# A change to a kernel

A Trainium2 kernel in raw Bass. Each change is traced through the code before it is run; then its result is given, and at the end why.

## The inputs

The reference program's inputs, by name, type and shape:

~~~text
x: float32 [6250, 160]
src: int32 [100000]
dst: int32 [100000]
edge_attr_10: float32 [100000, 10]
edge_attr_12: float32 [100000, 12]
edge_attr_3: float32 [100000, 3]
edge_attr_4: float32 [100000, 4]
edge_attr_64: float32 [100000, 64]
edge_attr_8: float32 [100000, 8]
node_vec1: float32 [6250, 1]
node_vec1_n2: float32 [6250, 1]
node_vec1_n3: float32 [6250, 1]
L0_gnn_W_sc0: float32 [64, 64]
L0_gnn_W_sc1: float32 [32, 32]
L0_gnn_W_l1_0: float32 [64, 64]
L0_gnn_W_l1_1: float32 [32, 32]
L0_gnn_W_fc1: float32 [12, 100]
L0_gnn_W_fc2: float32 [100, 192]
L0_gnn_W_l2_0: float32 [96, 64]
L0_gnn_W_l2_1: float32 [96, 32]
L1_gnn_Ws_sc_a: float32 [64, 64]
L1_gnn_Wv_sc_a: float32 [32, 32]
L1_gnn_Ws_sc_c: float32 [64, 64]
L1_gnn_Wv_sc_c: float32 [32, 32]
L1_gnn_Ws_l1_a: float32 [64, 64]
L1_gnn_Wv_l1_a: float32 [32, 32]
L1_gnn_Ws_l1_c: float32 [64, 64]
L1_gnn_Wv_l1_c: float32 [32, 32]
L1_gnn_W_fc1: float32 [10, 100]
L1_gnn_W_fc2: float32 [100, 192]
L1_gnn_Ws_l2_a: float32 [96, 96]
L1_gnn_Wv_l2_a: float32 [96, 96]
L1_gnn_Ws_l2_c: float32 [96, 96]
L1_gnn_Wv_l2_c: float32 [96, 96]
L1_gnn_Ws_l3: float32 [96, 64]
L1_gnn_Wv_l3: float32 [96, 32]
L2_gnn_W_skip0: float32 [64, 96]
L2_gnn_W_skip1: float32 [32, 32]
L2_gnn_W_nl0: float32 [64, 64]
L2_gnn_W_nl1: float32 [32, 32]
L2_gnn_W_fc1: float32 [64, 64]
L2_gnn_W_fc2: float32 [64, 224]
L2_gnn_W_out_s: float32 [96, 96]
L2_gnn_W_out_v: float32 [128, 32]
L3_gnn_sc_w0: float32 [64, 64]
L3_gnn_sc_w1: float32 [32, 32]
L3_gnn_lin1_w0: float32 [64, 64]
L3_gnn_lin1_w1: float32 [32, 32]
L3_gnn_fc_w1: float32 [8, 64]
L3_gnn_fc_w2: float32 [64, 192]
L3_gnn_lin2_w0: float32 [96, 64]
L3_gnn_lin2_w1: float32 [96, 32]
L3_gnn_lin3_w: float32 [96, 1]
~~~

## The kernel

This version passes the check below. Parts that the changes do not touch are left out, as marked.

~~~python
from contextlib import ExitStack
import numpy as np
import concourse.bass as bass
from concourse import mybir
F32 = mybir.dt.float32
I32 = mybir.dt.int32
BF16 = mybir.dt.bfloat16
U16 = mybir.dt.uint16
ALU = mybir.AluOpType
ACT = mybir.ActivationFunctionType
N = 6250
E = 100000
D = 160
BN = 123
NB = 51
NPAD = BN * NB
LAST = N - (NB - 1) * BN
EC = 782
EPAD = 128 * EC
NOKEY = NPAD - 1
G = 4
GE = 128 * G
NG = 252
ROWS = EPAD + GE
RA, RB = 36, 72
CHA, CHB = 34, 16
NCHA = EC // CHA
SB0, SB1 = 102, 144
SBU = (2, 0, 2, 0)
NT0 = 49
SLOOP = NT0 * sum(SBU)
assert SB0 + 2 * SLOOP + 2 * SB1 == EC and EC % CHA == 0
BLK, LAG = 4, 10
ND, KT = 13, 3
NBK = -(-NB // BLK)
def chunks(c0, n):
    return [(c, min(CHB, c0 + n - c)) for c in range(c0, c0 + n, CHB)]
BCH = [chunks(0, SB0), chunks(SB0 + SLOOP, SB1), chunks(SB0 + 2 * SLOOP + SB1, SB1)]
BL0 = [SB0, SB0 + SLOOP + SB1]
MAGIC = 12582912.0
C_S, C_X = float(np.sin(np.pi / 8)), float(np.cos(np.pi / 8))
R3 = float(np.sqrt(3.0))
LAYERS = [
# ... lines 44 to 48 left out
YC, SRCC, LOCC = 30, 34, 35
SHC, DSTC, LOCB, POSC = 64, 69, 70, 71
_INS = [
# ... lines 52 to 60 left out
def program(nc, A, out):
    ctx = ExitStack()
    with ctx:
        def sb(name, shape, dt=F32):
            return ctx.enter_context(nc.sbuf_tensor(name, shape, dt))
        def sem(name):
            return ctx.enter_context(nc.semaphore(name))
        TA = nc.dram_tensor("TA", (ROWS, RA), F32).ap()
        TB = nc.dram_tensor("TB", (ROWS, RB), F32).ap()
        PB = nc.dram_tensor("PB", (EPAD, RB - 64), F32).ap()
        HT = nc.dram_tensor("HT", (NPAD, D), F32).ap()
        SC = nc.dram_tensor("SC", (NPAD, 192), F32).ap()
        X = sb("X", [BN, NB, D])
        ACC = sb("ACC", [128, NB * 4 * BN])
        WK = sb("WK", [128, 11736])
        NP = WK[:, 8704:11736]
        PS = ctx.enter_context(nc.psum_tensor("PS", [128, 4096], F32))
# ... lines 78 to 81 left out
        SA, SCC = sb("SA", [BN, NB]), sb("SCC", [BN, NB])
        STT = sb("STT", [BN, NB, 6])
        MV = sb("MV", [BN, NB, 2])
        VE, RS, NM = sb("VE", [BN, NB]), sb("RS", [BN, NB]), sb("NM", [BN, NB])
        ANG, KK, SN, CS = sb("ANG", [BN, NB]), sb("KK", [BN, NB]), sb("SN", [BN, NB]), sb("CS", [BN, NB])
        TI = [sb("TIA", [64, 256], I32), sb("TIB", [64, 256], I32)]
        BKO = [sb("BKOA", [128, 256]), sb("BKOB", [128, 256])]
        NIF = sb("NIF", [1, 1])
        NI = [sb("NIA", [1, 1], I32), sb("NIB", [1, 1], I32)]
        FLG = sb("FLG", [1, 1], I32)
        WS = [sb("WS0", [64, 128]), sb("WS1", [128, 128]), sb("WS2", [64, 160]), sb("WS3", [64, 128])]
        KV = [sb("KV0", [96, 192]), sb("KV1", [96, 2, 192]), sb("KV2", [96, 192]), sb("KV3", [96, 192])]
        F1 = [sb(f"F1_{l}", [p["kf"], p["hid"]]) for l, p in enumerate(LAYERS)]
        FB = [sb(f"FB{l}", [6 * p["kf"], p["hid"]], BF16) if l != 2 else None for l, p in enumerate(LAYERS)]
# ... lines 96 to 102 left out
        F2 = [sb(f"F2_{l}", [p["hid"], p["wn"]]) for l, p in enumerate(LAYERS)]
        OS = [ACC[0:96, 24000 + o:24000 + o + n] for o, n in ((0, 64), (64, 128), (192, 96), (288, 64))]
        OV = [ACC[0:p, 24352 + o:24352 + o + n] for o, n, p in ((0, 32, 96), (32, 64, 96), (96, 32, 128), (128, 32, 96))]
        OS[1], OV[1] = (t.rearrange("p (a n) -> p a n", a=2) for t in (OS[1], OV[1]))
        WO = [sb(f"WO{l}", [p["ch"], p["nch"], (160, 320, 192, 160)[l]]) for l, p in enumerate(LAYERS)]
        L3W = sb("L3W", [96, 1])
        ZERO = sb("ZERO", [128, 1])
        RSC = sb("RSC", [128, 2])
        def wk(a, n, p=128):
            return WK[0:p, a:a + n]
# ... lines 113 to 118 left out
        PX = ACC[:, 0:EC * (RB - 64)].rearrange("p (c f) -> p c f", f=RB - 64)
# ... lines 120 to 125 left out
        LT, ONE = NP[:, 0:128], NP[:, 128:256]
        CNT, INC, OFF = (NP[:, 256 + i * NB:256 + (i + 1) * NB] for i in range(3))
        CF = NP[:, 410:411]
        GI, CMP, BASF = NP[:, 640:896], NP[0:NB, 896:1152], NP[:, 1152:1408]
        GRP, DD, DDB, NGF = NP[0:NB, 411:412], NP[0:NB, 412:413], NP[0:NB, 1408:1536], NP[0:1, 413:414]
        ICC = NP[0:NB, 414:415]
        at = 0
        def take(n, p=128):
            nonlocal at
            v = WK[0:p, at:at + n]
            at += n
            return v
        TT = [take(G * RB) for _ in range(4)]
        GB = [take(G * D).rearrange("p (t f) -> p t f", t=G) for _ in range(2)]
        ET = [take(GE) for _ in range(2)]
        HH = [take(GE) for _ in range(2)]
        OH = [take(G * BN).rearrange("p (t f) -> p t f", t=G) for _ in range(2)]
        MS = [take(G * 480) for _ in range(2)]
# ... lines 144 to 152 left out
        XS = [twf[:, i * 144:(i + 1) * 144].bitcast(BF16).rearrange("p (t f) -> p t f", t=G) for i in range(4)]
        XR = twf[:, 576:624].rearrange("p (t f) -> p t f", t=G)
        SL = [tx.rearrange("p t c f -> p (t c f)")[:, u * RB:(u + 2) * RB] for u in range(4)]
# ... lines 156 to 158 left out
        EV = [NP[0:BN, 1408 + i * 352:1760 + i * 352] for i in range(2)]
        SK = [NP[0:BN, 2112 + i * 192:2304 + i * 192] for i in range(2)]
        OUTB = WK[0:BN, 0:NB * D].rearrange("p (j d) -> p j d", j=NB)
        SB = 10
        SK3 = [WK[0:BN, NB * D + i * SB * D:NB * D + (i + 1) * SB * D].rearrange("p (j d) -> p j d", j=SB) for i in range(2)]
        OO = [WK[0:BN, 2432 + i * 192:2624 + i * 192] for i in range(2)]
        SG = [WK[0:BN, 2816 + i * 96:2912 + i * 96] for i in range(2)]
        FP = [WK[0:BN, 3008 + i * 160:3168 + i * 160] for i in range(2)]
        hz = [WK[0:BN, 3328 + i * 320:3648 + i * 320] for i in range(2)]
        RW = [NP[0:96, 1856 + i * 96:1952 + i * 96] for i in range(4)]
        RWT = [NP[0:96, 2368 + i * 96:2464 + i * 96] for i in range(4)]
        RW3s, RW3v = NP[0:96, 2880:2944], NP[0:96, 2944:2976]
        def bank(i, n=512, p=128):
            return PS[0:p, i * 512:i * 512 + n]
# ... lines 173 to 179 left out
        nT, nR = [bank(4), bank(5)], [bank(6), bank(7)]
        s_key, s_x, s_ld, s_w, s_ws, s_sh = (sem(n) for n in ("s_key", "s_x", "s_ld", "s_w", "s_ws", "s_sh"))
        s_g, s_gm = sem("s_g"), sem("s_gm")
        s_d, s_a, s_p = sem("s_d"), sem("s_a"), sem("s_p")
        s_zf = sem("s_zf")
        s_cn, s_cp, s_pos, s_bk = sem("s_cn"), sem("s_cp"), sem("s_pos"), sem("s_bk")
        s_sq, s_sqd, s_shd = sem("s_sq"), sem("s_sqd"), sem("s_shd")
        s_fl, s_gc, s_gi, s_gd, s_gq, s_rk = (sem(n) for n in ("s_fl", "s_gc", "s_gi", "s_gd", "s_gq", "s_rk"))
        s_nx, s_tb, s_free, s_tab = sem("s_nx"), sem("s_tb"), sem("s_free"), sem("s_tab")
        s_stg, s_prep = [sem("s_stg0"), sem("s_stg1")], sem("s_prep")
        s_ra, s_rb = [sem("s_ra0"), sem("s_ra1")], [sem("s_rb0"), sem("s_rb1")]
        s_bl, s_bs = ([sem(f"{n}{i}") for i in range(4)] for n in ("s_bl", "s_bs"))
        s_px = sem("s_px")
        s_ve, s_sd, s_st = sem("s_ve"), sem("s_sd"), sem("s_st")
        s_h, s_tp, s_ht, s_po, s_ev, s_xn = (sem(n) for n in ("s_h", "s_tp", "s_ht", "s_po", "s_ev", "s_xn"))
        s_hd = [[sem(f"s_hd{l}{i}") for i in range(2)] for l in range(4)]
        s_oo, s_xo, s_wz, s_wo, s_pa, s_ox, s_tl = (sem(n) for n in ("s_oo", "s_xo", "s_wz", "s_wo", "s_pa", "s_ox", "s_tl"))
        s_sk = [[sem(f"s_sk{l}{i}") for i in range(2)] for l in (2, 3)]
        s_o, s_sg, s_hz = sem("s_o"), sem("s_sg"), sem("s_hz")
        s_an, s_sn = sem("s_an"), sem("s_sn")
        s_az, s_le, s_out = sem("s_az"), sem("s_le"), sem("s_out")
        s_go, s_pe, s_sp = sem("s_go"), sem("s_pe"), sem("s_sp")
        s_rt, s_rc, s_rp = sem("s_rt"), sem("s_rc"), sem("s_rp")
        class Edge:
            def __init__(self, l):
                self.L = [sem(f"e{l}_L{i}") for i in range(4)]
                self.G = [sem(f"e{l}_G{i}") for i in range(2)]
                self.T, self.E, self.F1, self.S, self.F2, self.M, self.A, self.V, self.D, self.N, self.X = (
                    sem(f"e{l}_{n}") for n in ("T", "E", "F1", "S", "F2", "M", "A", "V", "D", "N", "X"))
        EG = [Edge(l) for l in range(4)]
        block = ctx.enter_context(nc.Block())
        NKEYS = 2
        loads = []
        def kron(l, a, col, W):
            t = KV[l][:, a, :] if l == 1 else KV[l][:, :]
            for c in range(3):
                loads.append((t[32 * c:32 * c + 32, col + 32 * c:col + 32 * c + 32], W))
# ... lines 217 to 233 left out
        for l, n in enumerate(("L0_gnn_W_fc", "L1_gnn_W_fc", "L2_gnn_W_fc", "L3_gnn_fc_w")):
            loads += [(F1[l][:, :], w[n + "1"]), (F2[l][:, :], w[n + "2"])]
        loads += [(OS[0], w["L0_gnn_W_l2_0"]), (OV[0], w["L0_gnn_W_l2_1"]),
                  (OS[2], w["L2_gnn_W_out_s"]), (OV[2], w["L2_gnn_W_out_v"]),
# ... lines 238 to 240 left out
        for l, p in enumerate(LAYERS):
            ns = 96 if l == 2 else 64
            for a in range(2 if l == 1 else 1):
# ... lines 244 to 247 left out
                for f0, m, col, nn, src in blocks:
                    for k in range(p["nch"]):
                        x0, x1 = max(f0, k * p["ch"]), min(f0 + m, (k + 1) * p["ch"])
                        if x0 < x1:
                            places.append((WO[l][x0 - k * p["ch"]:x1 - k * p["ch"], k, col:col + nn],
                                           src[x0 - f0:x1 - f0, :]))
        def ended(lo, t):
            j = t - 1 if lo == 2 else t
            return j // BLK if 0 <= j < NB and (j % BLK == BLK - 1 or j == NB - 1) else None
        for l in (0, 1, 3):
            nf = LAYERS[l]["kf"]
            for i, k in enumerate((0, 1, 2, 0, 1, 0)):
                places.append((FB[l][nf * i:nf * (i + 1), :], FP3[l][k]))
        def htile(l, j):
            return slice(j * BN, (j + 1) * BN)
        @block.sync
        def _(eng):
# ... lines 265 to 291 left out
            def rows_b(t, c, m, sm):
                st = t[:, 0:m * RB].rearrange("p (c f) -> p c f", f=RB)
                eng.dma_start(st[:, :, 0:64], ev[:, c:c + m, :] if isinstance(c, int) else ev[:, bass.ds(c, m), :])\
                   .then_inc(sm, 16)
                eng.dma_start(st[:, :, 64:RB], pv[:, c:c + m, :] if isinstance(c, int) else pv[:, bass.ds(c, m), :])\
                   .then_inc(sm, 16)
# ... lines 298 to 305 left out
            def put(j):
                eng.wait_ge(s_xo, NB * 3 + j + 1)
                r = BN if j < NB - 1 else LAST
                eng.dma_start(out[j * BN:j * BN + r, :], X[0:r, j, :]).then_inc(s_out, 16)
            for l, p in enumerate(LAYERS):
                e, b = EG[l], 0 if p["t"] == "A" else 1
                R, T = (RA, TA) if b == 0 else (RB, TB)
# ... lines 313 to 320 left out
                def load(i, u):
                    eng.wait_ge(e.M, i * 4 + (u + 1))
                    eng.wait_ge(e.N, i * 4 + (u + 1))
                    r = eng.value_load(TI[b][32:33, bass.ds(i * 4 + (u + 1), 1)], min_val=0, max_val=EPAD)
                    eng.dma_start(TT[u][:, 0:G * R], T[bass.ds(r, GE), :].rearrange("(p t) f -> p (t f)", t=G))\
                       .then_inc(e.L[u], 16)
                if l < 2:
                    def slot(i, u):
                        if not isinstance(i, int) or l:
                            eng.wait_ge(s_bs[u], i * (16 * SBU[u]) + 16 * SBU[u] * NT0 * l)
                            eng.sem_inc(s_sp, 1)
                        rows_b(SL[u], i * sum(SBU) + (BL0[l] + sum(SBU[:u])), SBU[u], s_bl[u])
                    for u in range(4):
                        load(0, u)
                    eng.wait_ge(s_xn, NB * (l + 1))
                    for i in range(2):
                        eng.wait_ge(s_hd[l][i], 16 * (NB - NB // 2 if i == 0 else NB // 2))
                    for u in (0, 2):
                        slot(0, u)
                    with eng.Fori(1, NT0) as i:
                        for u in range(4):
                            load(i, u)
                            if SBU[u]:
                                slot(i, u)
                with eng.Fori(NT0 if l < 2 else 0, n + 1) as i:
                    for u in range(4):
                        load(i, u)
                for u in range(4):
                    eng.wait_ge(e.L[u], n * 16 + 16)
                eng.sem_inc(s_sp, 1)
                if l < 2:
                    eng.wait_ge(s_le, l + 1)
                    for c, m in BCH[l + 1]:
                        eng.wait_ge(s_free, k - 1)
                        rows_b(stageM[k % 2], c, m, s_stg[k % 2])
                        k += 1
# ... lines 357 to 360 left out
                if l == 3:
                    eng.sem_inc(s_tl, 1)
                    eng.wait_ge(s_le, 4)
                    for k in range(-(-NB // SB)):
                        if k >= 2:
                            for j in range((k - 2) * SB, (k - 1) * SB):
                                put(j)
                        m = min(SB, NB - k * SB)
                        eng.dma_start(SK3[k % 2][:, 0:m, :],
                                      SC[k * SB * BN:(k * SB + m) * BN, 0:160].rearrange("(j p) d -> p j d", p=BN))\
# ... lines 371 to 375 left out
        def _(eng):
# ... lines 377 to 402 left out
            def fill(st, sl):
                eng.tensor_copy(st[:, :, SRCC:SRCC + 1].bitcast(I32), keyB[:, sl].unsqueeze(2)).then_inc(s_prep, 1)
                eng.tensor_scalar(st[:, :, LOCC:LOCC + 1], keyA[:, sl].unsqueeze(2), 1.0, None, ALU.add).then_inc(s_prep, 1)
            def place(T, ps, st, sm):
                for q in range(st.shape[1]):
                    eng.indirect_dma_start(out=T[:, :], out_offset=bass.IndirectOffsetOnAxis(ap=ps(q), axis=0),
                                           in_=st[:, q, :], in_offset=None).then_inc(sm, 16)
# ... lines 410 to 413 left out
            for case in range(2):
                with eng.If_eq(flag.val, 0) if case == 0 else eng.If_ne(flag.val, 0):
                    if case == 1:
                        eng.wait_ge(s_pos, 1)
                    for k in range(NCHA):
# ... lines 419 to 427 left out
                        if k >= 1:
                            eng.wait_ge(s_ra[(k - 1) % 2], 16 * ((k - 1) // 2 + 1) * (1 if case == 0 else CHA))
                            eng.sem_inc(s_free, 1)
                    k = NCHA - 1
                    eng.wait_ge(s_ra[k % 2], 16 * (k // 2 + 1) * (1 if case == 0 else CHA))
                    eng.sem_inc(s_free, 1)
            eng.wait_ge(s_zf, 32)
            eng.sem_inc(s_tab, 1)
            k = NCHA
            cnt = [0, 0]
            stg_ = [16 * ((NCHA + 1) // 2), 16 * (NCHA // 2)]
            def move(cs, stg):
                nonlocal k
                for n, (c, m) in enumerate(cs):
                    stg_[k % 2] += 32
                    eng.wait_ge(s_stg[k % 2], stg_[k % 2])
                    st = stg[k % 2][:, 0:m * RB].rearrange("p (c f) -> p c f", f=RB)
                    place(TB, lambda q: st[:, q, POSC:POSC + 1].bitcast(I32), st, s_rb[k % 2])
                    cnt[k % 2] += 16 * m
                    if n >= 1:
                        eng.wait_ge(s_rb[(k - 1) % 2], cnt[(k - 1) % 2])
                        eng.sem_inc(s_free, 1)
                    k += 1
                eng.wait_ge(s_rb[(k - 1) % 2], cnt[(k - 1) % 2])
                eng.sem_inc(s_free, 1)
            move(BCH[0], stage)
            for l, p in enumerate(LAYERS):
# ... lines 455 to 457 left out
                    eng.wait_ge(s_bk, NKEYS)
                    eng.wait_ge(s_px, 16)
                    eng.memset(ACC[:, 0:NB * p["nch"] * BN], 0.0).then_inc(s_az, 1)
                elif l <= 2:
                    move(BCH[l], stageM)
                if l == 2:
                    for u in (0, 2):
                        eng.wait_ge(s_bs[u], 16 * SBU[u] * NT0 * 2)
                    eng.sem_inc(s_tab, 1)
                eng.wait_ge(s_bk, NKEYS)
                n = eng.value_load(NI[b][0:1, 0:1], min_val=NT0 + 1, max_val=NG // 4 - 1)
                m = 32 if l >= 2 else 16
                eng.wait_ge(s_hd[l][0], m * (NB - NB // 2))
                eng.wait_ge(s_hd[l][1], m * (NB // 2))
                def gather(i, u):
                    idx = TT[u][:, 0:G * R].rearrange("p (t f) -> p t f", t=G)
                    eng.wait_ge(e.L[u], i * 16 + 16)
                    eng.wait_ge(e.M, i * 4 + (u + 3))
                    eng.sem_inc(s_go, 1)
                    for t in range(G):
                        eng.indirect_dma_start(
                            out=GB[u % 2][:, t, :], out_offset=None, in_=HT[:, :],
                            in_offset=bass.IndirectOffsetOnAxis(ap=idx[:, t, vc:vc + 1].bitcast(I32), axis=0))\
                           .then_inc(e.G[u % 2], 16)
                def scatter(i, u):
                    r = SBU[u]
                    st = SL[u][:, 0:r * RB].rearrange("p (c f) -> p c f", f=RB)
                    eng.wait_ge(s_bl[u], i * 32 + (32 * NT0 * l + 32))
                    eng.sem_inc(s_go, 1)
                    place(TB, lambda q: st[:, q, POSC:POSC + 1].bitcast(I32), st, s_bs[u])
                if l < 2:
                    with eng.Fori(0, NT0) as i:
                        for u in range(4):
                            gather(i, u)
                            if SBU[u]:
                                scatter(i, u)
                with eng.Fori(NT0 if l < 2 else 0, n) as i:
                    for u in range(4):
                        gather(i, u)
        @block.tensor
        def _(eng):
            eng.wait_ge(s_gm, 2)
            eng.wait_ge(s_g, 11)
            eng.wait_ge(s_gm, 4)
            for b in range(NKEYS):
                eng.wait_ge(s_cn, b + 1)
# ... lines 504 to 515 left out
            for i in range(4):
                m = eng.transpose(psN[0][0:96, i * 96:(i + 1) * 96], RW[i], ident[0:96, 0:96])
            m.then_inc(s_rt, 1)
            eng.wait_ge(s_rc, 1)
            for a in range(2):
                eng.matmul(psN[1][0:96, a * 96:a * 96 + 64], RWT[a], RW3s, start=True, stop=True)
                m = eng.matmul(psN[1][0:96, a * 96 + 64:a * 96 + 96], RWT[2 + a], RW3v, start=True, stop=True)
            m.then_inc(s_rp, 1)
            def phase(lo, ln):
                def tnode(j):
                    base = ln * NB
                    if ln == 1:
                        eng.wait_ge(s_hz, j + 1)
                    else:
                        eng.wait_ge(s_h, base + j + 1)
                    if base + j >= 2:
                        eng.wait_ge(s_ht, base + j - 1)
                    o, i_ = nT[j % 2], ident[0:BN, 0:BN]
                    if ln == 1:
                        eng.transpose(o[:, 0:BN], hz[j % 2][:, 0:128], i_)
                        eng.transpose(o[0:96, 128:128 + BN], hz[j % 2][:, 128:224], i_)
                        m = eng.transpose(o[0:96, 256:256 + BN], hz[j % 2][:, 224:320], i_)
                    else:
                        eng.transpose(o[0:64, 0:BN], h[j % 4][:, 0:64], i_)
                        m = eng.transpose(o[0:96, 128:128 + BN], h[j % 4][:, 64:160], i_)
                    m.then_inc(s_tp, 1)
# ... lines 542 to 598 left out
            for l, p in enumerate(LAYERS):
# ... lines 600 to 603 left out
                R = RA if b == 0 else RB
# ... lines 605 to 608 left out
                def edge_t(i, u, d):
                    u2, c = (u + d) % 4, (u + d) // 4
                    ef = TT[u2][:, 0:G * R].rearrange("p (t f) -> p t f", t=G)
                    eng.wait_ge(e.L[u2], i * 16 + (16 * c + 16))
                    if not (isinstance(i, int) and i * 4 + u + d == 0):
                        eng.wait_ge(e.E, i * 4 + (u + d))
                    if l != 2:
                        if d == 3:
                            eng.wait_ge(e.D, i * (4 * ND) + (u + 1) * ND)
                        else:
                            eng.wait_ge(e.X, 1)
                    eng.sem_inc(s_pe, 1)
                    for t in range(G):
                        if l != 2:
                            m = eng.transpose(psTb[0:6 * kf_, t * 128:(t + 1) * 128], XS[u2][:, t, 0:6 * kf_], identb[:, :])
                            continue
                        m = eng.transpose(psT[0:kf_, t * 128:(t + 1) * 128], ef[:, t, p["c0"]:p["c0"] + kf_], ident[:, :])
                    m.then_inc(e.T, 1)
                def edge_f1(i, u, d):
                    q = (u + d) % 2
                    eng.wait_ge(e.E, i * 4 + (u + d + 1))
                    if not (isinstance(i, int) and i * 4 + u + d == 0):
                        eng.wait_ge(e.S, i * 4 + (u + d))
                    eng.sem_inc(s_pe, 1)
                    if l != 2:
                        m = eng.matmul(psH[0:hid, :], FB[l][:, :], ET[q].bitcast(BF16)[0:6 * kf_, 0:GE], start=True, stop=True)
                    else:
                        m = eng.matmul(psH[0:hid, :], F1[l][:, :], ET[q][0:kf_, :], start=True, stop=True)
                    m.then_inc(e.F1, 1)
                def edge_f2(i, u, d):
                    q = (u + d) % 2
                    eng.wait_ge(e.S, i * 4 + (u + d + 1))
                    eng.wait_ge(e.M, i * 4 + (u + d + 3))
                    for t in range(G):
                        m = eng.matmul(psW[q][:, t, 0:wn], HH[q][0:hid, t * 128:(t + 1) * 128], F2[l][:, :],
                                       start=True, stop=True)
                    m.then_inc(e.F2, 1)
                def edge_a(i, u):
                    q = u % 2
                    ms = MS[q][:, 0:G * nm].rearrange("p (t f) -> p t f", t=G)
                    eng.wait_ge(e.M, i * 4 + (u + 5))
                    eng.wait_ge(e.N, i * 4 + (u + 5))
                    eng.wait_ge(e.V, i * 4 + (u + 1))
                    for k in range(nch):
                        for t in range(G):
                            m = eng.matmul(psA[q][0:ch, k * BN:(k + 1) * BN], ms[:, t, k * ch:(k + 1) * ch], OH[q][:, t, :],
                                           start=(t == 0), stop=(t == G - 1))
                    m.then_inc(e.A, 1)
# ... lines 657 to 671 left out
                eng.wait_ge(e.T, n * 4 + 3)
                eng.wait_ge(e.F1, n * 4 + 2)
                eng.wait_ge(e.F2, n * 4 + 1)
                eng.wait_ge(e.E, n * 4 + 2)
                eng.wait_ge(e.S, n * 4 + 2)
# ... lines 677 to 679 left out
        def _(eng):
# ... lines 681 to 683 left out
            def phase(lo, ln):
                if ln is not None:
                    eng.sem_inc(EG[ln].N, 4)
                def root(k):
                    eng.wait_ge(s_ve, ln * NBK + k + 1)
                    sl = slice(k * BLK, min(NB, (k + 1) * BLK))
                    eng.activation(VE[:, sl], VE[:, sl], ACT.Sqrt).then_inc(s_sd, 1)
# ... lines 691 to 703 left out
                def evac(j):
                    base = ln * NB
                    eng.wait_ge(s_po, base + j + 1)
                    if j >= 2:
                        eng.wait_ge(s_hd[ln][j % 2], (32 if ln >= 2 else 16) * (j // 2))
                    if base + j >= 2:
                        eng.wait_ge(s_xn, base + j - 1)
                    w = 352 if ln == 2 else 320
                    eng.activation(EV[j % 2][:, 0:w], nR[j % 2][0:BN, 0:w], ACT.Copy,
                                   scale=Z1[:, j:j + 1] if ln in (0, 3) else 1.0).then_inc(s_ev, 1)
                def store(j):
                    eng.wait_ge(s_ev, ln * NB + j + 1)
                    eng.dma_start(HT[htile(ln, j), :], EV[j % 2][:, 0:160]).then_inc(s_hd[ln][j % 2], 16)
                    if ln >= 2:
                        k = 192 if ln == 2 else 160
                        eng.dma_start(SC[htile(ln, j), 0:k], EV[j % 2][:, 160:160 + k]).then_inc(s_hd[ln][j % 2], 16)
                def gate(j):
                    eng.wait_ge(s_o, j + 1)
                    if j >= 2:
                        eng.wait_ge(s_xo, 2 * NB + j - 1)
                    eng.activation(SG[j % 2], OO[j % 2][:, 0:96], ACT.Sigmoid).then_inc(s_sg, 1)
                def clear(j):
                    if j == 0:
                        eng.wait_ge(s_wz, 5)
                        if lo == 1:
                            a = NB * LAYERS[1]["nch"] * BN
                            eng.activation(ACC[:, a:], ZERO[:, :].to_broadcast([128, NB * BN]), ACT.Copy)
                    eng.wait_ge(s_oo, lo * NB + j + 1)
                    m = LAYERS[lo]["nch"] * BN
                    x = eng.activation(ACC[:, j * m:(j + 1) * m], ZERO[:, :].to_broadcast([128, m]), ACT.Copy)
                    if j == NB - 1:
                        x.then_inc(s_az, 1)
                def spare(j):
                    eng.wait_ge(s_oo, lo * NB + j + 1)
                    eng.activation(OUTB[:, j, :], psO[j % 4][0:BN, 0:160], ACT.Copy).then_inc(s_ox, 1)
# ... lines 739 to 765 left out
            for l, p in enumerate(LAYERS):
# ... lines 767 to 771 left out
                def edge_e(i, u, d):
                    eng.wait_ge(e.T, i * 4 + (u + d + 1))
                    if not (isinstance(i, int) and i * 4 + u + d < 2):
                        eng.wait_ge(e.F1, i * 4 + (u + d - 1))
                    if l != 2:
                        m = eng.activation(ET[(u + d) % 2].bitcast(BF16)[0:6 * kf_, 0:GE], psTb[0:6 * kf_, 0:GE], ACT.Copy)
                    else:
                        m = eng.activation(ET[(u + d) % 2][0:kf_, :], psT[0:kf_, :], ACT.Copy)
                    m.then_inc(e.E, 1)
                def edge_s(i, u, d):
                    eng.wait_ge(e.F1, i * 4 + (u + d + 1))
                    if not (isinstance(i, int) and i * 4 + u + d < 2):
                        eng.wait_ge(e.F2, i * 4 + (u + d - 1))
                    eng.activation(HH[(u + d) % 2][0:hid, :], psH[0:hid, :], p["fn"], scale=p["scale"]).then_inc(e.S, 1)
                edge_e(0, 0, 0)
# ... lines 787 to 789 left out
                def edge_n(i, u):
                    q = u % 2
                    R, y1 = (RB, SHC) if l == 2 else (RA, YC + 1)
                    tb = TT[u][:, 0:G * R].rearrange("p (t f) -> p t f", t=G)
                    m4 = MS[q][:, 0:G * (96 + 3 * vb)].rearrange("p (t f) -> p t f", t=G)
                    eng.wait_ge(e.D, i * (4 * ND) + (u * ND + KT))
                    for t in range(G):
                        for c in range(3):
                            m = eng.activation(m4[:, t, 96 + vb * c:160 + vb * c], tt_[q][:, t, :], ACT.Copy,
                                               scale=tb[:, t, y1 + c:y1 + c + 1])
                    m.then_inc(e.N, 1)
# ... lines 801 to 808 left out
        def _(eng):
            own = 0
            def v(ins):
                nonlocal own
                own += 1
                ins.then_inc(s_d, 1)
                return own
            def w_(k=None):
                eng.wait_ge(s_d, own if k is None else k)
# ... lines 818 to 820 left out
            def rank(ps, b, sm):
                k = 0
                v_ = 0
                for q in range(NB):
                    t = (cum, kf)[q % 2]
                    eng.tensor_tensor_scan(t, masks[:, q, :], z16, OFF[:, q:q + 1], ALU.add, ALU.add).then_inc(sm, 1)
                    v_ += 1
                    eng.wait_ge(sm, v_)
                    eng.copy_predicated(pos, masks[:, q, :].bitcast(U16), t).then_inc(sm, 1)
                    v_ += 1
                eng.wait_ge(sm, v_)
                eng.tensor_copy(ps, pos).then_inc(s_pos, 1)
            for b, key in enumerate((keyA, keyB)):
# ... lines 834 to 880 left out
                w_()
                eng.tensor_scalar(TI[b][32:33, :], BASF[32:33, :], 0.0, float(EPAD), ALU.max, ALU.min).then_inc(s_bk, 1)
                eng.wait_ge(s_bk, b + 1)
                if b == 0:
# ... lines 885 to 913 left out
            w_()
            eng.sem_inc(s_tb, 1)
            eng.wait_ge(s_w, 16 * len(loads))
            eng.wait_ge(s_g, 12)
            r32 = float(1 / np.sqrt(32.0))
            r96 = float(1 / np.sqrt(96.0))
            def mul(t, c):
                v(eng.tensor_scalar(t, t, float(c), None, ALU.mult))
# ... lines 922 to 934 left out
            c = r96 / 4 / 8
            v(eng.tensor_scalar(OS[3], OS[3], RSC[0:96, 0:1], float(c), ALU.mult, ALU.mult))
            mul(OV[3], c)
            v(eng.tensor_scalar(L3W[:, :], L3W[:, :], RSC[0:96, 0:1], float(0.1 * c), ALU.mult, ALU.mult))
            eng.wait_ge(s_rt, 1)
            eng.tensor_copy(NP[0:96, 2368:2752], psN[0][0:96, 0:384]).then_inc(s_rc, 1)
            eng.wait_ge(s_rp, 1)
            for a in range(2):
                v(eng.tensor_scalar(OS[1][:, a, :], psN[1][0:96, a * 96:a * 96 + 64], RSC[0:96, 0:1], C_X / 4, ALU.mult, ALU.mult))
                v(eng.tensor_scalar(OV[1][:, a, :], psN[1][0:96, a * 96 + 64:a * 96 + 96], C_X / 4, None, ALU.mult))
            eng.wait_ge(s_x, 64)
            v(eng.tensor_tensor(SA[:, :], Z1, Z3[:, :], ALU.mult))
            v(eng.tensor_tensor(SCC[:, :], Z2, Z3[:, :], ALU.mult))
            v(eng.tensor_copy(identb[:, :], ident[:, :]))
            for l in (0, 1, 3):
                v(eng.tensor_copy(FP3[l][0], F1[l][:, :]))
            w_()
            for l in (0, 1, 3):
                v(eng.tensor_tensor(FR[l], F1[l][:, :], FP3[l][0], ALU.subtract))
            w_()
            for l in (0, 1, 3):
# ... lines 956 to 959 left out
            w_()
            eng.sem_inc(s_ws, 1)
            def phase(lo, ln):
                if ln is not None:
                    eng.sem_inc(EG[ln].M, 4)
                    eng.sem_inc(EG[ln].V, 1)
                    eng.sem_inc(EG[ln].A, 1)
                def stats(k):
                    js = range(k * BLK, min(NB, (k + 1) * BLK))
                    sl = slice(js[0], js[-1] + 1)
                    if lo is not None:
                        eng.wait_ge(s_xo, lo * NB + js[-1] + 1)
                    for j in js:
                        v(eng.bn_stats(STT[:, j, :], X[:, j, :]))
                    w_()
                    for j in js:
                        v(eng.bn_aggr(MV[:, j, :], STT[:, j, :]))
                    w_()
                    eng.tensor_scalar(VE[:, sl], MV[:, sl, 1], 1e-5, None, ALU.add).then_inc(s_ve, 1)
                def norm(k):
                    sl = slice(k * BLK, min(NB, (k + 1) * BLK))
                    eng.wait_ge(s_sd, ln * NBK + k + 1)
                    v(eng.reciprocal(RS[:, sl], VE[:, sl]))
                    w_()
                    eng.scalar_tensor_tensor(out=NM[:, sl], in0=MV[:, sl, 0], scalar=-1.0, in1=RS[:, sl],
                                             op0=ALU.mult, op1=ALU.mult).then_inc(s_st, 1)
                def hscale(j):
                    eng.wait_ge(s_h, NB + j + 1)
                    if j >= 2:
                        eng.wait_ge(s_tp, NB + j - 1)
                    for c0, m in ((0, 64), (64, 96)):
                        o = hz[j % 2][:, 2 * c0:2 * c0 + 2 * m].rearrange("p (a f) -> p a f", a=2)
                        x = eng.tensor_tensor(o, h[j % 4][:, c0:c0 + m].unsqueeze(1).to_broadcast([BN, 2, m]),
                                              ZZ[:, :, j:j + 1].to_broadcast([BN, 2, m]), ALU.mult)
                    x.then_inc(s_hz, 1)
                def hcopy(j):
                    base = ln * NB
                    eng.wait_ge(s_tp, base + j + 1)
                    if base + j >= 2:
                        eng.wait_ge(s_po, base + j - 1)
                    t, o = hT[j % 2], nT[j % 2].rearrange("p (a n) -> p a n", a=4)
                    r, a = (128, 3) if ln == 1 else (64, 2)
                    eng.tensor_copy(t[0:r, 0, 0:BN], o[0:r, 0, 0:BN])
                    eng.tensor_copy(t[0:96, 1:a, 0:BN], o[0:96, 1:a, 0:BN]).then_inc(s_ht, 1)
                def xnode(j):
                    eng.wait_ge(s_ev, ln * NB + j + 1)
                    if ln < 2:
                        eng.tensor_tensor(X[:, j, :], X[:, j, :], EV[j % 2][:, 160:320], ALU.add).then_inc(s_xn, 1)
                    else:
                        eng.sem_inc(s_xn, 1)
# ... lines 1010 to 1034 left out
                def fin2(j):
                    eng.wait_ge(s_sg, j + 1)
                    o, s, f = OO[j % 2], SG[j % 2], FP[j % 2]
                    v(eng.tensor_tensor(f[:, 0:64], o[:, 0:64], s[:, 0:64], ALU.mult))
                    v(eng.tensor_tensor(f[:, 64:160].rearrange("p (c w) -> p c w", c=3),
                                        o[:, 96:192].rearrange("p (c w) -> p c w", c=3),
                                        s[:, 64:96].unsqueeze(1).to_broadcast([BN, 3, 32]), ALU.mult))
                    w_()
                    eng.tensor_tensor(X[:, j, :], X[:, j, :], f, ALU.add).then_inc(s_xo, 1)
# ... lines 1044 to 1071 left out
                for t in range(NB + (LAG + 1 if ln is not None else 0)):
                    n = t - LAG
                    if lo is not None and t < NB:
                        xout(t)
                    if lo == 2 and 1 <= t <= NB:
                        fin2(t - 1)
                    if ln is not None:
                        if ln == 1 and 0 <= n + 2 < NB:
                            hscale(n + 2)
                        if 0 <= n + 1 < NB:
# ... lines 1082 to 1088 left out
                        if k is not None:
                            norm(k)
                if lo == 2 and ln is None:
                    fin2(NB - 1)
                if lo is not None:
                    eng.wait_ge(s_xo, (lo + 1) * NB)
            phase(None, 0)
            for l, p in enumerate(LAYERS):
# ... lines 1097 to 1100 left out
                R = RA if b == 0 else RB
# ... lines 1102 to 1107 left out
                def parts(u):
                    c0, kf = p["c0"], p["kf"]
                    ef = TT[u][:, 0:G * RA].rearrange("p (t f) -> p t f", t=G)[:, :, c0:c0 + kf]
                    x, xr = XS[u], XR[:, :, 0:kf]
                    hh = x[:, :, 0:3 * kf].rearrange("p t (a f) -> p t a f", a=3)
                    mm = x[:, :, 3 * kf:5 * kf].rearrange("p t (a f) -> p t a f", a=2)
                    return (lambda: eng.tensor_copy(hh, ef.unsqueeze(2).to_broadcast([128, G, 3, kf])),
                            lambda: eng.tensor_tensor(xr, ef, x[:, :, 0:kf], ALU.subtract),
                            (lambda: eng.tensor_copy(mm, xr.unsqueeze(2).to_broadcast([128, G, 2, kf])),
                             lambda: eng.tensor_tensor(x[:, :, 5 * kf:6 * kf], xr, x[:, :, 3 * kf:4 * kf], ALU.subtract)))
                if l != 2:
# ... lines 1119 to 1122 left out
                    for u in range(3):
                        eng.wait_ge(e.L[u], 16)
                        x0, x1, x2 = parts(u)
                        for x in (x0, x1) + x2:
                            v(x())
                            w_()
                    eng.sem_inc(e.X, 1)
                def bucket(i, u):
                    return eng.value_load(TI[b][0:1, bass.ds(i * 4 + u, 1)], min_val=0, max_val=NB - 1)
                def add(i, u, q, j):
                    eng.wait_ge(e.A, i * 4 + (u + 2))
                    eng.tensor_tensor(acc[:, bass.ds(j, 1), :], acc[:, bass.ds(j, 1), :],
                                      psA[q][0:ch, 0:na].unsqueeze(1), ALU.add).then_inc(e.V, 1)
                with eng.Fori(0, n) as i:
                    for u in range(4):
# ... lines 1138 to 1143 left out
                        W = psW[q]
                        done = 0
                        def op(ins):
                            nonlocal done
                            ins.then_inc(e.D, 1)
                            done += 1
                            return done
                        def need(k):
                            eng.wait_ge(e.D, i * (4 * ND) + (u * ND + k))
                        y1 = tb[:, :, yc + 1:yc + 4] if l != 2 else tb[:, :, yc:yc + 3]
                        y1b = y1.unsqueeze(3)
                        eng.wait_ge(e.L[u], i * 16 + 16)
                        eng.wait_ge(e.A, i * 4 + (u + 1))
                        op(eng.scalar_tensor_tensor(out=OH[q], in0=iota1[:, :].unsqueeze(1).to_broadcast([128, G, BN]),
                                                    scalar=BKO[b][:, bass.ds(i * 4 + (u + 1), 1)],
                                                    in1=tb[:, :, lc:lc + 1].to_broadcast([128, G, BN]),
                                                    op0=ALU.add, op1=ALU.is_equal))
                        eng.wait_ge(e.G[q], i * 128 + (u // 2 * 64 + 64))
                        if l != 2:
                            y0 = tb[:, :, yc:yc + 1]
                            u3 = (u + 3) % 4
                            x0, x1, x2 = parts(u3)
                            need(1)
                            kp = op(eng.tensor_tensor(tp[q], e1, y1b.to_broadcast([128, G, 3, 32]), ALU.mult))
                            eng.wait_ge(e.F2, i * 4 + (u + 1))
                            eng.wait_ge(e.N, i * 4 + (u + 4))
                            kt = op(eng.tensor_tensor(tt_[q], W[:, :, 64:128], e0, ALU.mult))
# ... lines 1171 to 1193 left out
                        else:
                            need(1)
                            kp = op(eng.tensor_tensor(tp[q], e1, y1b.to_broadcast([128, G, 3, 32]), ALU.mult))
                            eng.wait_ge(e.F2, i * 4 + (u + 1))
                            eng.wait_ge(e.N, i * 4 + (u + 4))
                            kt = op(eng.tensor_tensor(tt_[q], W[:, :, 64:128], e0, ALU.mult))
# ... lines 1200 to 1223 left out
                            need(done)
                            eng.sem_inc(e.M, 1)
                        assert done == ND, done
                        add(i, u, 1 - q, j)
                j = eng.value_load(TI[b][0:1, bass.ds(n * 4, 1)], min_val=0, max_val=NB - 1)
                eng.wait_ge(e.A, n * 4 + 2)
                eng.wait_ge(e.V, n * 4 + 1)
                eng.wait_ge(e.F1, n * 4 + 2)
                eng.wait_ge(e.F2, n * 4 + 1)
                eng.wait_ge(e.T, n * 4 + 3)
                if l < 2:
                    for u in (0, 2):
                        eng.wait_ge(s_bs[u], 16 * SBU[u] * NT0 * (l + 1))
                eng.tensor_tensor(acc[:, bass.ds(j, 1), :], acc[:, bass.ds(j, 1), :],
                                  psA[1][0:ch, 0:na].unsqueeze(1), ALU.add).then_inc(s_le, 1)
                eng.wait_ge(s_le, l + 1)
                phase(l, l + 1 if l < 3 else None)
def kernel(**inputs):
# ... lines 1242 to 1246 left out
    def rows(t, n):
        return _np.concatenate([t, _np.zeros((n - t.shape[0],) + t.shape[1:], t.dtype)])
    def key(t):
        return _np.concatenate([t, _np.full((EPAD - E,), NOKEY, t.dtype)])
# ... lines 1251 to 1264 left out
    for name in _INS:
        t = host[name]
        arrays[f"in_{name}"] = t
        args[name] = nc.dram_tensor(f"in_{name}", t.shape, _mybir.dt.from_np(t.dtype), kind="ExternalInput").ap()
    o = nc.dram_tensor("out_0", (N, D), _mybir.dt.float32, kind="ExternalOutput").ap()
# ... lines 1270 to 1275 left out
~~~

## The check

Each version is built for the chip and then run in the instruction-level simulator with its race detector on. The run must end, and the outputs must be finite and agree with the reference within bounds. A version can fail by a data race, a semaphore race, a deadlock, NaN or inf, wrong values, a read of memory that it has not written, or a refusal by the build. The simulator fills memory that was never written with NaN and refuses most reads of bytes that still belong to an earlier tile.

## Change 1, to the kernel above

~~~diff
--- before.py
+++ after.py
@@ -26,7 +26,7 @@
 CHA, CHB = 34, 16
 NCHA = EC // CHA
 SB0, SB1 = 102, 144
-SBU = (2, 0, 2, 0)
+SBU = (1, 1, 1, 1)
 NT0 = 49
 SLOOP = NT0 * sum(SBU)
 assert SB0 + 2 * SLOOP + 2 * SB1 == EC and EC % CHA == 0
@@ -335,7 +335,7 @@
                     eng.wait_ge(s_xn, NB * (l + 1))
                     for i in range(2):
                         eng.wait_ge(s_hd[l][i], 16 * (NB - NB // 2 if i == 0 else NB // 2))
-                    for u in (0, 2):
+                    for u in range(4):
                         slot(0, u)
                     with eng.Fori(1, NT0) as i:
                         for u in range(4):
@@ -461,7 +461,7 @@
                 elif l <= 2:
                     move(BCH[l], stageM)
                 if l == 2:
-                    for u in (0, 2):
+                    for u in range(4):
                         eng.wait_ge(s_bs[u], 16 * SBU[u] * NT0 * 2)
                     eng.sem_inc(s_tab, 1)
                 eng.wait_ge(s_bk, NKEYS)
@@ -485,15 +485,19 @@
                     eng.wait_ge(s_bl[u], i * 32 + (32 * NT0 * l + 32))
                     eng.sem_inc(s_go, 1)
                     place(TB, lambda q: st[:, q, POSC:POSC + 1].bitcast(I32), st, s_bs[u])
+                def pause(i, u, k):
+                    eng.wait_ge(e.G[u % 2], i * 128 + (u // 2 * 64 + 16 * k))
                 if l < 2:
                     with eng.Fori(0, NT0) as i:
                         for u in range(4):
+                            scatter(i, u)
                             gather(i, u)
-                            if SBU[u]:
-                                scatter(i, u)
+                            pause(i, u, 3)
                 with eng.Fori(NT0 if l < 2 else 0, n) as i:
                     for u in range(4):
                         gather(i, u)
+                        if l != 2:
+                            pause(i, u, 3)
         @block.tensor
         def _(eng):
             eng.wait_ge(s_gm, 2)
@@ -1232,7 +1236,7 @@
                 eng.wait_ge(e.F2, n * 4 + 1)
                 eng.wait_ge(e.T, n * 4 + 3)
                 if l < 2:
-                    for u in (0, 2):
+                    for u in range(4):
                         eng.wait_ge(s_bs[u], 16 * SBU[u] * NT0 * (l + 1))
                 eng.tensor_tensor(acc[:, bass.ds(j, 1), :], acc[:, bass.ds(j, 1), :],
                                   psA[1][0:ch, 0:na].unsqueeze(1), ALU.add).then_inc(s_le, 1)
~~~

### Trace

1. Hunks in the diff's order.
 - `SBU` goes from `(2, 0, 2, 0)` to `(1, 1, 1, 1)`. It feeds `SLOOP`, the slot widths of `SL[u]`, and the counts on `s_bs[u]`.
 - On the sync queue the first trip now calls `slot(0, u)` for four u instead of two.
 - On GpSimd, the `l == 2` wait on `s_bs` covers four u.
 - `pause` is new: a GpSimd wait on `e.G[u % 2]`. The loop for `l < 2` now runs scatter, gather, pause, and the tail loop adds a pause when `l != 2`.
 - On VectorE, the wait on `s_bs` before the last accumulation covers four u.

2. Constants. `SLOOP = 49 * 4 = 196`, as before. The assert gives 102 + 392 + 288 = 782 = EC. `BCH` and `BL0` do not move. The column of a slot is `i * 4 + BL0[l] + u`, so trip 0 covers 102..105 and trip 48 covers 294..297 for l = 0. The next block starts at 298, which is `SB0 + SLOOP`. Every column is moved once.

3. Do the four slots overlap in SBUF? `SL[u]` spans columns `u * 72` to `(u + 2) * 72`, so neighbouring views do overlap by 72. The accesses are narrower, though: `rows_b` writes `t[:, 0:m * RB]` with m = 1, and `scatter` reads `SL[u][:, 0:r * RB]` with r = 1. The ranges used are 0:72, 72:144, 144:216 and 216:288. The old code used 0:144 and 144:288, so the union is the same 288 columns.

4. Slot counts. Each `slot` adds 32 to `s_bl[u]` (two DMAs, both required). The scatter waits for `i * 32 + (32 * 49 * l + 32)`: 32 at trip 0 and 1568 at trip 48 for l = 0, then 1600 at the first trip of l = 1. Each scatter adds 16 to `s_bs[u]`. The slot refill waits for `i * 16 + 784 * l`: 16 at trip 1, 768 at trip 48, and 784 at trip 0 of l = 1. Each is the full total of everything issued before on that semaphore, and the next increment cannot be issued until the refill has happened. Two slots of one u are never in flight together.

5. End of the streams. VectorE waits for `784 * (l + 1)` on each of four `s_bs`, and GpSimd for 1568 on each at l = 2. 49 scatters of 16 per layer make exactly these sums. Table TB is therefore complete before `s_tab` is raised.

6. Does scatter ahead of gather close a cycle? Scatter (i, u) needs `slot(i, u)`, which sync issues after `load(i, u)`. That load waits for `e.M >= i * 4 + (u + 1)`. M starts at 4, so it needs tile (i - 1, u) finished, whose gather GpSimd issued four tiles earlier. The slot also needs scatter (i - 1, u), likewise earlier. For trip 0 the slots need `s_xn` and `s_hd[l]`, both from the node phase that precedes the edge loop, and GpSimd waits for the same `s_hd` before its loop. No cycle appears in the printed lines.

7. Can `pause` itself hang? It stands after the gather it counts, and that gather has four DMAs of 16 each. It waits for 48 of them, so it ends without help from a later instruction.

8. What does the pause count, trip by trip? `gather(i, u)` issues four indirect DMAs, for t = 0..3, and each carries `.then_inc(e.G[u % 2], 16)`. At i = 0, u = 0 the semaphore runs 0 to 64 and the pause waits for `0 + 0 + 48`. At i = 0, u = 2 it runs 64 to 128 and the pause waits for 112. At i = 5, u = 1 it starts from 640 and waits for 688. At i = 48, u = 3 it starts at 6208 and waits for 6256.

9. Are other gathers on that semaphore finished when a new one starts? `gather(i, u)` waits for `e.M >= i * 4 + (u + 3)`, which is tile u - 2 finished. VectorE finishes that tile only after `eng.wait_ge(e.G[q], i * 128 + (u // 2 * 64 + 64))`, the full count. So the base is settled, and only the four DMAs of the current gather are in flight on it.

10. Which increments meet 48 out of 64? All four DMAs are issued back to back, with no wait between them. The Trainium skill's DMA page states that two DMAs through the same engine or queue are not ordered in completion, and that a count below the full one does not tell which bytes have landed. The fourth DMA's engine increments can fill the count while one of the first three is still open. So the threshold of 48 can be met by t = 0, 1, 2, by t = 0, 1, 3, or by a mixture of partial increments. That is a wait that different increments can meet.

11. Does a line close that question? No instruction orders the four DMAs among themselves, and `pause` is the wait placed directly behind them. The printed waits on DMA semaphores elsewhere take the full sum: 64 for e.G, 32 for `s_bl`, `16 * m` totals on `s_rb`. Streams with two batches in flight have one semaphore per parity, as in `s_ra`, `s_rb` and `s_stg`. The pause is the first printed wait to stop part way through a batch of concurrent DMAs.

12. Does the partial count damage data? Nothing on GpSimd after the pause reads GB; the next work is scatter or gather for the next u. The consumer on VectorE still waits for the full 64. Slot reuse in GB is still guarded by `e.M`. So values stay right, and the defect lies in the semaphore alone.

13. Remaining places. In the tail loop the pause is skipped at l = 2 but active at l = 3, with the same partial threshold. New operands are none. Parts of the VectorE and sync bodies are left out and do not bear on the four increments of one gather.

14. Weighing. Slot geometry, counts, ordering and progress all close. The remaining fault is `eng.wait_ge(e.G[u % 2], i * 128 + (u // 2 * 64 + 16 * k))` with k = 3, met at the first trip of layer 0. A detector that treats concurrent DMA completions as unordered should report it as a semaphore race. The chance of a pass rests on the simulator ordering the DMAs of one GpSimd queue, which the page does not support.

Verdict before the run: it fails with a semaphore race (chance of passing: 27 in 100).

### Result

The version failed with a semaphore race.

~~~text
SemaphoreRace: Pool (I-4597) waits for semaphore $191 e0_G0 >= 48, which can be met by Pool (I-4581) (incremented it to 16), Pool (I-4584) (incremented it to 32), Pool (I-4587) (incremented it to 48) and also by Pool (I-4584) (incremented it to 32), Pool (I-4587) (incremented it to 48), Pool (I-4590) (incremented it to 64): on hardware the wait may pass after either.
~~~

## Trying a fix

Step 10 found this fault. Pool wait I-4597 is the pause of u = 0, asking e0_G0 for 48; I-4581, I-4584, I-4587 and I-4590 are that gather's four DMAs. Both pause calls pass 3; each must ask for all 64, the only count no subset reaches.

~~~diff
--- before.py
+++ after.py
@@ -493,10 +493,10 @@
                             scatter(i, u)
                             gather(i, u)
-                            pause(i, u, 3)
+                            pause(i, u, 4)
                 with eng.Fori(NT0 if l < 2 else 0, n) as i:
                     for u in range(4):
                         gather(i, u)
                         if l != 2:
-                            pause(i, u, 3)
+                            pause(i, u, 4)
         @block.tensor
         def _(eng):
~~~

With 4, each pause asks for the total issued so far on its semaphore, the same count VectorE awaits, so every increment is needed. The next gather of that parity starts after the pause. No later instruction is needed to reach the count, so no deadlock arises, and no semaphore or space is added. The remaining risk is a second fault in the four-slot stream, which the early stop hid; its counts close in the printed lines. Chance of passing: 88 in 100.

The patched version passed the check.

The run confirms that with 64 in both `pause` calls the race is gone and that the four-slot stream shows no second fault in the check. The patch cures the fault but adds more order than needed: GpSimd now waits for the fourth gather DMA too, so that DMA no longer overlaps the next tile's scatter or gather. The two edits were run only together.

## Why change 1 failed

The deciding rule comes from the message: a wait must not be meetable by different increments. The Trainium skill's DMA page agrees on the hardware: DMAs on one queue need not complete in order, and a partial count does not tell which bytes landed.

In the kernel before the change the same four increments were safe because the printed waits on e.G took the full 64, and the wait on `e.M` in `gather` holds back the next gather of that parity until VectorE has passed its wait.

On a chip the early pass would do no harm here: the pause only throttles GpSimd, VectorE still waited for all 64 before reading GB, and `e.M` guards slot reuse. Only the checker objects. No chip run is shown.

The trace in hindsight. Steps 8 to 11 decided it, and they hold. The message's second set is t = 1, 2, 3, which step 10 does not list but covers where it says that the fourth DMA can fill the count while one of the first three is still open.

Recounted: 112 at (0, 2), 688 at (5, 1), 6256 at (48, 3); refill waits 768 and 784; columns 294..297 in trip 48. The result settles the doubt in step 14: the checker does not order the completions of these DMAs of one GpSimd queue.

Step 12, that values stay right, was not tested on the failing version, whose run gave only the race; it rests on the printed 64 wait and on `e.M`. The pass of the patched version does not test it either, since there the pause takes the full count. Step 13's remark on left-out parts is a guess about lines that are not printed.

To carry over. When a wait is placed behind several DMAs that share one semaphore, check that every increment which it does not count is ordered after the wait or after the increments that it counts. DMAs issued back to back with no wait between them have no such order. Either wait for their full sum, or give the awaited part a semaphore of its own, with the consumer waiting on both.
